# A change to a kernel

A Trainium2 kernel in raw Bass for eight cores. Each change is traced through the code before it is run; then its result is given, and at the end why.

## The inputs

From the reference program:

~~~python
kernel_name = 'mk_seq_preln_d1_jaxref_2048_92a719'
~~~

The reference program's inputs, by name, type and shape, before any split over the cores:

~~~text
L0_attn_x: float32 [8, 2048, 2048]
L0_attn_Wq: float32 [2048, 2048]
L0_attn_Wk: float32 [2048, 512]
L0_attn_Wv: float32 [2048, 512]
L0_attn_Wproj: float32 [2048, 2048]
L0_attn_q_gain: float32 [16]
L0_attn_q_A: float32 [2048, 16]
L0_attn_q_B: float32 [16, 2048]
L0_attn_k_A: float32 [2048, 16]
L0_attn_k_B: float32 [16, 512]
L0_attn_v_A: float32 [2048, 16]
L0_attn_v_B: float32 [16, 512]
L0_attn_p_A: float32 [2048, 16]
L0_attn_p_B: float32 [16, 2048]
L0_ffn_W_up: float32 [8192, 2048]
L0_ffn_W_gate: float32 [8192, 2048]
L0_ffn_W_down: float32 [2048, 8192]
~~~

## The kernel

This version passes the check below. Parts that the changes do not touch are left out, as marked.

~~~python
import numpy as np
from contextlib import ExitStack
import concourse.bass as bass
import concourse.mybir as mybir
from concourse.bass_utils import run_bass_kernel_spmd
F32 = mybir.dt.float32
BF16 = mybir.dt.bfloat16
I32 = mybir.dt.int32
AF = mybir.ActivationFunctionType
ALU = mybir.AluOpType
AX = mybir.AxisListType
B, T, D = 8, 2048, 2048
H, HKV, HD = 16, 4, 128
KV = HKV * HD
RANK = 16
DE = 8192
NT = T // 128
ND = D // 128
EPS_LN = 1e-5
EPS_RMS = float(np.finfo(np.float32).eps)
GAIN_MAX = 5.0
ENGS = ("sync", "gpsimd", "tensor", "vector", "scalar")
MAIN = {"tensor": "pe", "vector": "dv", "scalar": "ac", "gpsimd": "po"}
class Ctx:
    def __init__(self, handles):
        self.ops = {e: [] for e in ENGS}
        self.cnt = {}
        self.h = handles
        self.met = {}
    def new_sem(self, make, *names):
        for name in names:
            if name not in self.h:
                self.h[name] = make(name)
            self.cnt[name] = 0
    def wait(self, eng, *tokens):
        for tok in tokens:
            if tok is None:
                continue
            sem, tgt = tok
            assert 0 < tgt <= self.cnt[sem]
            if self.met.get((eng, sem), 0) >= tgt:
                continue
            self.met[eng, sem] = tgt
            h = self.h[sem]
            self.ops[eng].append(lambda e, h=h, tgt=tgt: e.wait_ge(h, tgt))
    def op(self, eng, fn, sem=None, inc=True):
        if not inc:
            self.ops[eng].append(fn)
            return None
        sem = sem or MAIN[eng]
        h = self.h[sem]
        self.cnt[sem] += 1
        self.ops[eng].append(lambda e, fn=fn, h=h: fn(e).then_inc(h, 1))
        return sem, self.cnt[sem]
    def dma(self, eng, sem, out, in_):
        h = self.h[sem]
        self.cnt[sem] += 16
        self.ops[eng].append(
            lambda e, o=out, i=in_, h=h: e.dma_start(
                out=o() if callable(o) else o, in_=i).then_inc(h, 16))
        return sem, self.cnt[sem]
    def now(self, sem):
        return (sem, self.cnt[sem]) if self.cnt[sem] else None
    def barrier(self):
        for eng in ENGS:
            self.wait(eng, *[self.now(s) for s in self.cnt if s not in ("gp", "gd")])
def make_consts():
    inv_freq = (1.0 / (np.float32(10000.0) **
                       (np.arange(0, 64, 2, dtype=np.float32) / np.float32(64.0))))
    freqs = np.arange(T, dtype=np.float32)[:, None] * inv_freq[None, :]
    def tiles(a):
        return np.ascontiguousarray(
            a.astype(np.float32).reshape(NT, 128, 32).transpose(1, 0, 2).reshape(128, 512))
# ... lines 74 to 79 left out
def build_program():
    nc = bass.Bass("TRN2", target_bir_lowering=False)
    C = make_consts()
    def inp(name, shape):
        return nc.dram_tensor(name, shape, F32, kind="ExternalInput").ap()
# ... lines 85 to 98 left out
    outT = nc.dram_tensor("outT", [D, T], F32, kind="ExternalOutput").ap()
    y_dram = nc.dram_tensor("y_scr", [4, 128, 16, 512], BF16, kind="Internal").ap()
    acc_d = nc.dram_tensor("acc_scr", [D, T], F32, kind="Internal").ap()
# ... lines 102 to 109 left out
    with ExitStack() as outer:
        def tensor(stack, make, name, shape, dt):
            if name not in made:
                made[name] = stack.enter_context(make(name, shape, dt))
            return made[name]
        def emit(general):
            ctx = Ctx(sems)
            ctx.new_sem(lambda n: outer.enter_context(nc.semaphore(n)),
# ... lines 118 to 126 left out
            def sbo(name, shape, dt):
                return tensor(outer, nc.sbuf_tensor, name, shape, dt)
# ... lines 129 to 152 left out
            def abs_load(slots, sems, frees):
                n = piece_next[0]
                if n >= len(pieces):
                    return
                piece_next[0] += 1
                mi, src, col = pieces[n]
                s = n % len(slots)
                wait("sync", frees[s])
                ld = dma("sync", sems[s], slots[s], src)
                pend.append((slots[s], col, ld, s))
            def abs_sum(eng, slots, sems, frees):
                buf, col, ld, s = pend.pop(0)
                wait(eng, ld)
                if eng == "scalar":
                    frees[s] = op("scalar", lambda e: e.activation(
                        buf, buf, AF.Abs, accum_out=pacc[:, col:col + 1]))
                else:
                    frees[s] = op("vector", lambda e: e.tensor_reduce(
                        pacc[:, col:col + 1], buf, AX.X, ALU.add, apply_absolute_value=True))
                abs_load(slots, sems, frees)
            frs = ExitStack()
            def sb(name, shape, dt):
                return tensor(frs, nc.sbuf_tensor, name, shape, dt)
            NCH = 12
# ... lines 177 to 197 left out
            NV = NT + 1
            vf_h = sb("vf", [128, NV * 128], F32)
            vf = vf_h[:].rearrange("p (t c) -> p t c", t=NV)
            wv = sb("wv", [128, NV], F32)
            NP_ = 8
            pr_h = sb("pring", [128, NP_ * 512], BF16)
            pr = [pr_h[:, i * 512:(i + 1) * 512] for i in range(NP_)]
            ss = sb("ss", [128, 8], F32)
            lss = sb("lss", [128, 8], F32)
            mq = sb("mq", [128, 8], F32)
            gv = sb("gv", [128, 20], F32)
            rden = sb("rden", [128, 4], F32)
            c1 = sb("c1", [128, 8], F32)
            t1s = [sb("t1a", [128, 4, 128], F32), sb("t1b", [128, 4, 128], F32)]
            ybs = [sb("yb0", [128, 4, 128], BF16), sb("yb1", [128, 4, 128], BF16),
                   sb("yb2", [128, 4, 128], BF16),
                   ya_h[:].rearrange("p (h c) -> p h c", h=4)]
            yst = [sb("yst0", [128, 4, 512], BF16), sb("yst1", [128, 4, 512], BF16)]
            pw_h = sb("pw", [128, 3 * 1024], F32)
            pw = [pw_h[:, i * 1024:(i + 1) * 1024] for i in range(3)]
            aq_h = sb("aq", [128, 1024], BF16)
            aq = aq_h[:, 0:768].rearrange("p (d r) -> p d r", d=ND)
            keep = sb("keep", [128, 128], BF16)
            neg = sb("neg", [128, 128], BF16)
            negt = sb("negt", [128, 128], BF16)
            dsh = aq_h[:].bitcast(F32).rearrange("p (h c) -> p h c", h=4)
            mx = sb("mx", [128, 20], F32)
            gn = sb("gn", [1, 16], F32)
            gflag = sb("gflag", [1, 2], I32)
# ... lines 227 to 231 left out
            G = tensor(frs, nc.psum_tensor, "gps", [128, 1536], F32)
            S = tensor(frs, nc.psum_tensor, "sps", [128, 1536], F32)
            Y = tensor(frs, nc.psum_tensor, "yps", [128, 1024], F32)
            TB = S[:, 1024:1536]
# ... lines 236 to 239 left out
            def rbank(i):
                return S[:, i * 512:(i + 1) * 512] if i < 3 else G[:, 1024:1536]
            def rbank_bf(i):
                return rbank(i).bitcast(BF16)
# ... lines 244 to 251 left out
            def load_w(g, c):
                i = (8 * g + c) % NCH
                wait("gpsimd", w_free[i])
                w_tok[g, c] = dma("gpsimd", "wc%d" % i, wch[i].rearrange("p d n -> p (d n)"),
                                  w_qkv[g, c])
# ... lines 257 to 260 left out
            def load_b(g):
                s = g % 2
                wait("gpsimd", zb, bm_free[s])
                dma("gpsimd", "bm%d" % s, bm[s][0:16, 0:512], b_q[:, g * 512:(g + 1) * 512])
                dma("gpsimd", "bm%d" % s, bm[s][16:32, 512:640], b_k[:, g * 128:(g + 1) * 128])
                bm_tok[g] = dma("gpsimd", "bm%d" % s, bm[s][32:48, 640:768],
                                b_v[:, g * 128:(g + 1) * 128])
# ... lines 268 to 293 left out
            TO = [0, 1, 2, 3, 15, 4, 14, 5, 13, 6, 12, 7, 11, 8, 10, 9]
# ... lines 295 to 317 left out
            def unit_banks(g, t):
                u = g * NT + TO.index(t)
                return (2 * u) % 3, (2 * u + 1) % 3
# ... lines 321 to 345 left out
            def unit_sq_q(g, t):
                bq, bk = unit_banks(g, t)
                wait("scalar", unit_tok[g, t, 0], sq_free)
                op("scalar", lambda e: e.activation(sq[:, 0:512], G[:, bq * 512:(bq + 1) * 512],
                                                    AF.Square))
            def unit_sq_k(g, t):
                bq, bk = unit_banks(g, t)
                vt = (g * NT + TO.index(t)) % NV
                assert vf_owner.get(vt) in y_posted
                vf_owner[vt] = g, t
                gk = G[:, bk * 512:bk * 512 + 256]
                wait("scalar", unit_tok[g, t, 1])
                unit_ready[g, t] = op("scalar", lambda e: e.activation(sq[:, 512:768], gk,
                                                                       AF.Square))
                wait("scalar", vf_free[vt])
                vf_tok[g, t] = op("scalar", lambda e: e.activation(
                    vf[:, vt, :], gk[:, 128:256], AF.Copy))
            def unit_ss(g, t):
                nonlocal sq_free, lss_free
                vt = (g * NT + TO.index(t)) % NV
                wait("vector", unit_ready[g, t], lss_free, mq_free)
                sq_free = op("vector", lambda e: e.reduce_sum(
                    ss[:, 0:6], sq[:].rearrange("p (h c) -> p h c", h=6), axis=AX.X))
                wait("vector", sq_free)
                m = op("vector", lambda e: e.tensor_scalar(ss[:, 6:7], ss[:, 5:6], 1e-24, None,
                                                           ALU.max))
                wait("vector", m, vf_free[vt])
                wv_tok[g, t] = op("vector", lambda e: e.reciprocal(wv[:, vt:vt + 1], ss[:, 6:7]))
                lss_free = wv_tok[g, t]
            def unit_ln(g, t):
                wait("scalar", sq_free, mq_free)
                a = op("scalar", lambda e: e.activation(lss[:, 0:5], ss[:, 0:5], AF.Ln,
                                                        bias=epsc[:, 1:2], scale=1.0))
                wait("scalar", a)
                unit_ready[g, t] = op("scalar", lambda e: e.activation(
                    lss[:, 0:5], lss[:, 0:5], AF.Exp, bias=0.0, scale=-0.5))
# ... lines 382 to 404 left out
            def unit_rot(g, t):
# ... lines 406 to 412 left out
                wait("gpsimd", cs2, qnd)
                wait("gpsimd", rab_free)
                op("gpsimd", lambda e: e.tensor_tensor(
                    ra.rearrange("p h (a c) -> p h a c", a=2), q4, cb, ALU.mult))
# ... lines 417 to 429 left out
            def unit_transpose(g, t, i, free):
                s = TO.index(t) % 2
                assert g == 0 or q_read[t] == g - 1
                out = rbank_bf(i)
                wait("tensor", cst, free, *unit_ready[g, t])
                for h in range(5):
                    tp = op("tensor", lambda e, h=h: e.transpose(
                        out[:, h * 128:(h + 1) * 128], qb[s][:, h, :], id_bf[:]))
                qb_free[s] = unit_end[0] = unit_ready[g, t] = tp
            def unit_evict(g, t, i):
                src = rbank_bf(i)
                wait("vector", unit_ready[g, t], qT_free[t], kv_free[g % 2])
                qT_tok[g, t] = op("vector", lambda e: e.tensor_copy(qT[:, t, :], src[:, 0:512]))
                kT_tok[g, t] = op("vector", lambda e: e.tensor_copy(
                    kT[g % 2][:, t * 128:(t + 1) * 128], src[:, 512:640]))
                return kT_tok[g, t]
# ... lines 446 to 449 left out
            def ln_load(j):
                s = j % 2
                wait("sync", x_free[s])
                rows = slice(TO[j] * 128, (TO[j] + 1) * 128)
                if s == 0:
                    ld = dma("sync", "xs0", xs[0], xb[rows, :])
                else:
                    dma("sync", "xs1", xs[1], xb[rows, 0:1024])
                    ld = dma("sync", "xs1", xs1b, xb[rows, 1024:2048])
                xl_tok[j] = ld
            def ln_halves(j):
                return ([xs[0][:, 0:1024], xs[0][:, 1024:2048]], [xs[1], xs1b])[j % 2]
            def ln_stats(j):
                halves = ln_halves(j)
                wait("vector", xl_tok[j], ln_mv[0])
                for k in range(4):
                    m = op("vector", lambda e, k=k: e.bn_stats(
                        st6[:, k, :], halves[k // 2][:, (k % 2) * 512:(k % 2 + 1) * 512]))
                wait("vector", m, ln_mv[1])
                return op("vector", lambda e: e.bn_aggr(mv[:, 0:2], st6[:]))
            def ln_rstd(m):
                wait("scalar", m)
                a = op("scalar", lambda e: e.activation(mv[:, 2:3], mv[:, 1:2], AF.Ln,
                                                        bias=epsc[:, 0:1], scale=1.0))
                wait("scalar", a)
                return op("scalar", lambda e: e.activation(mv[:, 3:4], mv[:, 2:3], AF.Exp,
                                                           bias=0.0, scale=-0.5))
            def ln_shift(a):
                wait("vector", a)
                ln_mv[0] = op("vector", lambda e: e.scalar_tensor_tensor(
                    mv[:, 4:5], mv[:, 0:1], -1.0, mv[:, 3:4], ALU.mult, ALU.mult))
            def ln_norm(j):
                s = j % 2
                halves = ln_halves(j)
                wait("scalar", ln_mv[0], xnb_free[s], xl_tok[j])
                for k in range(2):
                    a = op("scalar", lambda e, k=k: e.activation(
                        xnb[s][:, k * 1024:(k + 1) * 1024], halves[k], AF.Identity,
                        bias=mv[:, 4:5], scale=mv[:, 3:4]))
                ln_mv[1] = x_free[s] = a
                return a
# ... lines 491 to 508 left out
            def ln_lowrank(j, toks):
                nonlocal t_free
                js = slice(TO[j] * 128, (TO[j] + 1) * 128)
                wait("tensor", *toks)
                wait("tensor", t_free)
                for dt in range(ND):
                    tp = op("tensor", lambda e, dt=dt: e.matmul(
                        TB[0:48, 0:128], aq[:, dt, :], slabA[:, dt, js],
                        start=(dt == 0), stop=(dt == ND - 1)), inc=(dt == ND - 1))
                wait("vector", tp)
                t_free = xat_tok[TO[j]] = op("vector", lambda e: e.tensor_copy(
                    xat[:, js], TB[0:48, 0:128]))
# ... lines 521 to 567 left out
            NPAIR = len(pairs)
            PER = NPAIR // HKV
            LAG = 4
            ABS_A = 216
            W_LATE = 5
            def yts0():
                return made["xreg"][:, 0:4096].bitcast(BF16)
            def attention(general):
# ... lines 576 to 597 left out
                def turn():
                    ring.append(ring.pop(0))
                    return ring[-1]
                def due(queue, n):
                    for i, (slot, fn) in enumerate(queue):
                        if slot <= n:
                            queue.pop(i)
                            fn(n)
                            return True
                    return False
                def shift(n):
                    g, qt, _, _, _ = pairs[n]
                    bank = rbank(bank_of[n])
                    nch = qt // 4 + 1
                    wait("tensor", r_free[bank_of[n]], qT_tok[g, qt],
                         *[kT_tok[g, k] for k in range(qt + 1)])
                    last = ctx.now("gd")
# ... lines 615 to 640 left out
                def scores(n):
# ... lines 642 to 645 left out
                    bank = rbank(i)
                    wait("tensor", r_free[i], qT_tok[g, qt], kT_tok[g, kt], kT_tok[g, qt])
                    if general:
                        op("tensor", lambda e: e.matmul(
# ... lines 650 to 662 left out
                def soft(n):
                    g, qt, kt, first, last = pairs[n]
                    p = pr[n % NP_]
                    wait("scalar", s_tok[n], p_free[n % NP_])
                    a = op("scalar", lambda e: e.activation(
                        p, rbank(bank_of[n]), AF.Exp))
# ... lines 669 to 675 left out
                def weigh(n, slot):
# ... lines 677 to 681 left out
                    if first:
                        wait("tensor", y_free[y])
                    p = pr[n % NP_]
                    for h in range(4):
# ... lines 686 to 695 left out
                def y_place():
                    return len(y_of) % 2 if len(ring) == 4 else 0
                def y_start(g, qt, tp, slot):
# ... lines 699 to 702 left out
                    t1 = t1s[u % 2]
                    wait("vector", tp, *y_free)
                    m = op("vector", lambda e: e.reciprocal(
                        rden[:].rearrange("p (b h) -> p b h", b=2), Yv[y][:, :, :, 128]))
# ... lines 707 to 714 left out
                def late(slot, k):
                    return 2 * k if slot >= PER * (HKV - 1) else k
                def tm_read(slot):
                    for tile in open_tiles:
                        if tile[5] is y_reduce:
                            tile[1](slot)
                def y_product(tile, slot):
                    nonlocal tm_free
                    tm_read(slot)
                    g, qt, m = tile[2:5]
                    u = g * NT + TO.index(qt)
                    vb = vf[:, u % NV, :].unsqueeze(1).to_broadcast([128, 4, 128])
                    wait("gpsimd", m, vf_tok[g, qt], tm_free, rab_free)
                    tile[4] = op("gpsimd", lambda e: e.tensor_tensor(tm, t1s[u % 2][:], vb,
                                                                     ALU.mult))
                    tile[0] = slot + late(slot, 1)
                    tile[1] = lambda n: y_reduce(tile, n)
                    tile[5] = y_reduce
                def y_reduce(tile, slot):
# ... lines 734 to 737 left out
                    wait("vector", m, c_free[u % 2])
                    tm_free = rab_free = m = op("vector", lambda e: e.reduce_sum(c, tm,
                                                                                 axis=AX.X))
                    wait("vector", m, wv_tok[g, qt])
# ... lines 742 to 746 left out
                def y_finish(tile, slot):
                    nonlocal rab_free
                    g, qt, m = tile[2:5]
                    u = g * NT + TO.index(qt)
                    pos = u % 4
                    tm_read(slot)
                    if pos in yb_held:
                        yb_held[pos](slot)
                    y_posted.add((g, qt))
                    c = c1[:, u % 2 * 4:u % 2 * 4 + 4].unsqueeze(2).to_broadcast([128, 4, 128])
                    vb = vf[:, u % NV, :].unsqueeze(1).to_broadcast([128, 4, 128])
                    wait("gpsimd", m, rab_free)
                    m = op("gpsimd", lambda e: e.tensor_tensor(tm, vb, c, ALU.mult))
                    c_free[u % 2] = vf_free[u % NV] = m
                    wait("gpsimd", m, rd.get(pos))
                    m = op("gpsimd", lambda e: e.tensor_tensor(ybs[pos][:] if pos < 3 else ybs[pos],
                                                               t1s[u % 2][:], tm, ALU.add))
                    rab_free = t1_free[u % 2] = m
                    assert open_tiles.pop(0) is tile
                    def transpose(n):
                        if yb_held.get(pos) is transpose:
                            y_transpose(g, qt, m)
                    yb_held[pos] = transpose
                    for_bank.append((slot + late(slot, 3), transpose))
                def y_transpose(g, qt, yb_tok):
                    pos = (g * NT + TO.index(qt)) % 4
                    yb_held.pop(pos)
                    yb = ybs[pos]
                    i = turn()
                    out = rbank_bf(i)
                    wait("tensor", r_free[i], yb_tok)
                    for h in range(4):
                        tp = op("tensor", lambda e, h=h: e.transpose(
                            out[:, h * 128:(h + 1) * 128], yb[:, h, :], id_bf[:]))
                    rd[pos] = tp
                    next_slot.append(lambda: y_evict(g, qt, i, tp))
                def y_evict(g, qt, i, tp):
                    b, r = divmod(qt, 4)
                    k = (0, 0, 1, 1)[b]
                    wait("scalar", tp, ys_free[k], ys_first[0])
                    r_free[i] = op("scalar", lambda e: e.activation(
                        yst[k][:, :, r * 128:(r + 1) * 128],
                        rbank_bf(i)[:, 0:512].rearrange("p (h c) -> p h c", h=4), AF.Copy))
                    done = ys_done[b] = ys_done.get(b, 0) + 1
                    if done % 4 == 0:
                        wait("sync", r_free[i])
                        ys_free[k] = ys_tok[b] = dma(
                            "sync", "ys%d" % k, y_dram[b][:, 4 * g:4 * g + 4, :], yst[k][:])
                def place_unit(g, t):
                    i = turn()
                    unit_transpose(g, t, i, r_free[i])
                    def evict():
                        r_free[i] = unit_evict(g, t, i)
                    next_slot.append(evict)
                def unit_steps(g, t, part):
                    def do_qk(n):
                        unit_qk(g, t)
                        if (g, t) == (HKV - 1, TO[-1]):
                            ring.insert(0, 3)
                            r_free[3] = g_free[2]
                            y_free[1] = mq_read[0]
                        for_pool.append((n + 1, do_rot))
                    def do_rot(n):
                        tm_read(n)
                        unit_rot(g, t)
                        for_bank.append((n + 5, lambda m: place_unit(g, t)))
                    def do_ln(n):
                        unit_ln(g, t)
                        for_dve.insert(0, (n + 1, do_qk))
                    def do_ss(n):
                        unit_ss(g, t)
                        for_act.insert(0, (n + 1, do_ln))
                    def do_sq_k(n):
                        unit_sq_k(g, t)
                        for_dve.insert(0, (n + 1, do_ss))
                    if part == 0:
                        for_act.append((0, lambda n: unit_sq_q(g, t)))
                    else:
                        for_act.append((0, do_sq_k))
                def units():
                    for g in range(1, HKV):
                        for t in TO:
                            part = 0
                            for w in unit_mms(g, t):
                                if w:
                                    yield w
                                else:
                                    unit_steps(g, t, part)
                                    part += 1
                def tile_step(n, step):
                    for tile in open_tiles:
                        if tile[0] <= n and tile[5] is step:
                            tile[1](n)
                            return True
                    return False
                stream = units()
                done_mm, n_abs, n_av, bank_slot = 0, 0, 0, 0
                pw_args = (pw, ("pw0", "pw1", "pw2"), pw_free)
                for _ in range(3):
                    abs_load(*pw_args)
                UNIT_W = NT * 51
                n = -1
                while n < NPAIR or n_av < NPAIR or for_dve or for_bank or open_tiles or next_slot:
                    n += 1
                    g, r = divmod(n, PER)
                    if r == 0 and g < HKV - 1:
                        for c in range(8):
                            if (g + 1, c) not in w_tok:
                                load_w(g + 1, c)
                        load_b(g + 1)
                    if r == W_LATE and g + 2 < HKV:
                        for c in range(NCH - 8):
                            load_w(g + 2, c)
                    while next_slot:
                        next_slot.pop(0)()
                    if n < NPAIR:
                        scores(n)
                    if n >= bank_slot and due(for_bank, n):
                        bank_slot = n + 2
                    if g < HKV - 1:
                        want = UNIT_W * g + max(0, min(
                            UNIT_W, (r - W_LATE + 1) * UNIT_W // (PER - W_LATE)))
                        while done_mm < want:
                            done_mm += next(stream)
                    if g == HKV - 1:
                        for _ in stream:
                            pass
                    if n < NPAIR:
                        soft(n)
                    due(for_pool, n) or tile_step(n, y_finish) or tile_step(n, y_product)
# ... lines 877 to 883 left out
                    lag = 0
                    if n < NPAIR:
                        lag = (n * ABS_A // (3 * PER) if g < HKV - 1 else
                               ABS_A + (r + 1) * (256 - ABS_A) // PER) - n_abs
                    if not due(for_act, n) and lag > 0 and (g < HKV - 1 or lag > 2):
                        abs_sum("scalar", *pw_args)
                        n_abs += 1
                        lag -= 1
                    step = due(for_dve, n) or tile_step(n, y_reduce)
                    if lag > 0 and (not step or lag > 3):
                        abs_sum("vector", *pw_args)
                        n_abs += 1
# ... lines 896 to 898 left out
                    if n == PER * (HKV - 1) + 2:
                        wait("gpsimd", gemm_end[HKV - 1])
                        for i in range(16):
                            dma("gpsimd", "wp%d" % (i // 4), slabA_h[:, i * 2048:(i + 1) * 2048],
                                w_p[i])
                    if n == PER * (HKV - 1) + 90:
                        wait("sync", unit_end[0], ys_tok[0], kv_free[0])
                        yl_tok[0] = dma("sync", "yl0", yts0,
                                        y_dram[0].rearrange("p i t -> p (i t)"))
                while pend:
                    abs_sum("vector", *pw_args)
                assert not for_act and not for_pool and piece_next[0] == 256
                return [rab_free, p_free[(NPAIR - 1) % NP_], *ys_free, *pw_free,
                        *y_free, *r_free]
            start_at = {e: len(ctx.ops[e]) for e in ENGS}
            front_end = attention(general)
            end_at = {e: len(ctx.ops[e]) for e in ENGS}
            counts = {k: v for k, v in ctx.cnt.items() if k not in ("gp", "gd")}
            frs.close()
            def sk(name, shape, dt):
                return tensor(outer, nc.sbuf_tensor, name, shape, dt)
            slabB_h = sk("slabB", [128, ND * T], BF16)
            slabB = slabB_h[:].rearrange("p (s dt t) -> p s dt t", s=4, dt=ND)
            X = sk("xreg", [128, 18432], F32)
            ps = tensor(outer, nc.psum_tensor, "accps", [128, 4096], F32)
            def bank(i):
                return ps[:, i * 512:(i + 1) * 512]
            def xf(kb, n):
                return X[:, kb * 256:kb * 256 + n]
            def xh(kb, n):
                return X[:, kb * 256:kb * 256 + n // 2].bitcast(BF16)
            NB = 4
            PB = [0, 3, 1, 2]
# ... lines 932 to 937 left out
            accS, accQ = xf(68, 512), xf(70, 512)
            TBANK = [1, 2, 4, 5, 6]
            def xm(s, i):
                return places[(4 * s + i // 4) % 5][:, (i % 4) * 512:(i % 4 + 1) * 512]
            add_tok, apply_tok, sum_tok, sq_tok = {}, {}, {}, {}
            blk_end = [None] * NB
            stat_tok, rstd_tok, m2_free = [None] * NB, [None] * NB, [None] * NB
            xl_tok, xo_tok, mm_tok = {}, {}, {}
            tmp_free = [None, None]
            ya_bank_free = [None]
            ya_tok = [None]
            def load_y(s):
                wait("sync", *front_end)
                if s >= 2:
                    wait("sync", blk_end[s - 2])
                yl_tok[s] = dma("sync", "yl%d" % (s % 2), yts[s % 2]
                                .rearrange("p i t -> p (i t)"),
                                y_dram[PB[s]].rearrange("p i t -> p (i t)"))
            def load_x(s, g):
                n = 4 * s + g
                if n >= 5:
                    o, h = divmod(n - 5, 4)
                    wait("sync", apply_tok[o, 4 * h + 3], xo_tok[o, h], sq_tok[o, 4 * h + 3],
                         sum_tok[o, 4 * h + 3])
                wait("sync", *front_end)
                xl_tok[s, g] = dma(
                    "sync", "xl%d" % (n % 5), places[n % 5].rearrange("p (i t) -> p i t", i=4),
                    xT[g * 512:(g + 1) * 512, PB[s] * 512:(PB[s] + 1) * 512]
                    .rearrange("(i p) t -> p i t", p=128))
            def lowrank_y(s):
                wait("tensor", pab, yl_tok[s], ya_bank_free[0])
                for k in range(ND):
                    tp = op("tensor", lambda e, k=k: e.matmul(
                        bank(0)[0:48, :], pa[:, k, :], yts[s % 2][:, k, :],
                        start=(k == 0), stop=(k == ND - 1)), inc=(k == ND - 1))
                wait("scalar", tp, blk_end[s - 1] if s else None)
                ya_tok[0] = ya_bank_free[0] = op("scalar", lambda e: e.activation(
                    ya, bank(0)[0:48, :], AF.Copy))
            def proj_mm(s, i):
                n = s * ND + i
                bk = bank(TBANK[n % 5])
                if n >= 5:
                    wait("tensor", add_tok[divmod(n - 5, ND)])
                wait("tensor", ("wp%d" % (i // 4), 64), yl_tok[s])
                for k in range(ND):
                    op("tensor", lambda e, k=k: e.matmul(
                        bk, wpj[:, i, k, :], yts[s % 2][:, k, :],
                        start=(k == 0), stop=False), inc=False)
                wait("tensor", ya_tok[0])
                r = 32 * (i // 8)
                mm_tok[s, i] = op("tensor", lambda e: e.matmul(
                    bk, pb[r:r + 16, (i % 8) * 128:(i % 8 + 1) * 128], ya[r:r + 16, :],
                    start=False, stop=True))
                if i == ND - 1:
                    blk_end[s] = mm_tok[s, i]
            def proj_post(s, i):
                bk = bank(TBANK[(s * ND + i) % 5])
                g = i // 4
                x = xm(s, i)
                wait("vector", xl_tok[s, g], mm_tok[s, i])
                m = add_tok[s, i] = op("vector", lambda e: e.tensor_tensor(x, bk, x, ALU.add))
                wait("scalar", m)
                wait("gpsimd", m)
                if i == 0:
                    if s >= 1:
                        wait("scalar", stat_tok[s - 1])
                    a = op("scalar", lambda e: e.activation(accQ, x, AF.Square))
                else:
                    wait("scalar", sum_tok[s, i - 2] if i >= 3 else
                         (sum_tok[s - 1, ND - 1] if s else None))
                    a = op("scalar", lambda e: e.activation(sqs[i % 2], x, AF.Square))
                sq_tok[s, i] = a
                p = None
                if i == 1:
                    if s >= 1:
                        wait("gpsimd", stat_tok[s - 1], m2_free[s - 1])
                    p = op("gpsimd", lambda e: e.tensor_tensor(accS, xm(s, 0), x, ALU.add))
                elif i >= 2:
                    wait("gpsimd", sum_tok[s, i - 1])
                    p = op("gpsimd", lambda e: e.tensor_tensor(accS, accS, x, ALU.add))
                if i >= 1:
                    wait("gpsimd", a)
                    p = op("gpsimd", lambda e: e.tensor_tensor(accQ, accQ, sqs[i % 2], ALU.add))
                sum_tok[s, i] = p
                if i % 4 == 3:
                    wait("sync", m)
                    c = PB[s] * 512
                    xo_tok[s, g] = dma(
                        "sync", "xo%d" % ((4 * s + g) % 5),
                        acc_d[g * 512:(g + 1) * 512, c:c + 512]
                        .rearrange("(i p) t -> p i t", p=128),
                        places[(4 * s + g) % 5].rearrange("p (i t) -> p i t", i=4))
            def temps(s):
                if s < NB - 1:
                    return [late[:, 0:512], late[:, 512:1024]], late[:, 1024:1536]
                return sqs, accS
            def stats(s):
                m2 = temps(s)[1]
                wait("tensor", sum_tok[s, ND - 1], sq_tok[s, ND - 1], jm_set)
                wait("tensor", apply_tok[s - 1, ND - 1] if s else None, *front_end)
                s1 = op("tensor", lambda e: e.matmul(
                    bank(3), jm_f[:], accS, start=True, stop=True))
                stat_tok[s] = op("tensor", lambda e: e.matmul(
                    bank(7), jm_f[:], accQ, start=True, stop=True))
                wait("scalar", s1, *front_end)
                a = op("scalar", lambda e: e.activation(m2, bank(3), AF.Square))
                wait("vector", a, stat_tok[s])
                m = op("vector", lambda e: e.tensor_tensor(m2, bank(7), m2, ALU.subtract))
                wait("scalar", m)
                a = op("scalar", lambda e: e.activation(m2, m2, AF.Ln, bias=epsc[:, 0:1],
                                                        scale=1.0))
                wait("scalar", a)
                rstd_tok[s] = m2_free[s] = op("scalar", lambda e: e.activation(
                    bank(7), m2, AF.Exp, bias=0.0, scale=-0.5))
            def apply(s, i):
                tp = temps(s)[0][i % 2]
                wait("vector", rstd_tok[s], sum_tok[s, ND - 1], tmp_free[i % 2],
                     blk_end[s] if s == NB - 1 else None)
                m = op("vector", lambda e: e.tensor_tensor(tp, xm(s, i), bank(3), ALU.subtract))
                wait("vector", m)
                tmp_free[i % 2] = apply_tok[s, i] = op("vector", lambda e: e.tensor_tensor(
                    slabB[:, s, i, :], tp, bank(7), ALU.mult))
# ... lines 1060 to 1077 left out
            SA, SB, SC = xf(0, 2048), xf(16, 2048), xf(32, 2048)
# ... lines 1079 to 1081 left out
            NC, CE = 4, 16
# ... lines 1083 to 1089 left out
            NPAN = len(panels)
            MI = {"down": 0, "up": 1, "gate": 2}
# ... lines 1092 to 1100 left out
            def panel_src(k):
                kind, c, j = panels[k]
                if kind == "up":
                    return w_up[c * CE + j]
                if kind == "gate":
                    return w_gate[c * CE + j]
                return w_down[c * ND + j]
            def place(k):
                return 0 if k < 3 else (k - 2) % 3
            def load_panel(k):
                s = place(k)
                if k == 0:
                    wait("sync", blk_end[2])
                elif k < 3:
                    wait("sync", quant_tok[k - 1])
                elif k == 3:
                    wait("sync", blk_end[3])
                elif k == 4:
                    wait("sync", apply_tok[3, 15], xo_tok[3, 3])
                else:
                    wait("sync", quant_tok[k - 3])
                load_tok[k] = dma("sync", "ld%d" % s, (SA, SB, SC)[s], panel_src(k))
            def quant(k):
                src, t = (SA, SB, SC)[place(k)], tern[k % 3]
                mi = MI[panels[k][0]]
                wait("vector", load_tok[k])
                if k < 2:
                    wait("vector", blk_end[2])
                elif k == 2:
                    wait("vector", blk_end[3])
                else:
                    wait("vector", pan_tok[k - 3][3])
                m = op("vector", lambda e: e.tensor_scalar(
                    t, src, scl[:, 8 + mi:9 + mi], None, ALU.is_lt))
                wait("vector", m)
                quant_tok[k] = op("vector", lambda e: e.scalar_tensor_tensor(
                    t, src, scl[:, 4 + mi:5 + mi], t, ALU.is_gt, ALU.subtract))
            def load_acc(c, d):
                n = c * ND + d
                s = n % 3
                wait("gpsimd", *acc_free[s])
                if c >= 1:
                    wait("gpsimd", as_tok[n - ND])
                al_tok[n] = dma("gpsimd", "al%d" % s, accs[s], acc_d[d * 128:(d + 1) * 128, :])
            def mm_panel(k, tcs=(0, 1, 2, 3), before=()):
                kind, c, j = panels[k]
                s = k % 3
                st_ = (k % 2) * 4
                wait("tensor", quant_tok[k])
                for tc in tcs:
                    if k >= 2:
                        wait("tensor", evict[k - 2][tc])
                    elif st_ + tc in TBANK:
                        n = TBANK.index(st_ + tc)
                        wait("tensor", add_tok[3, 11 + (n - 59) % 5])
                    if tc == 3:
                        wait("tensor", *before)
                    for dt in range(16):
                        if kind == "down" and j == 0 and dt == 15:
                            wait("tensor", hid_last[tc])
                        mov = hid[:, dt, tc * 512:(tc + 1) * 512] if kind == "down" else \
                            slabB[:, tc, dt, :]
                        pan_tok[k][tc] = op("tensor", lambda e, tc=tc, dt=dt, mov=mov: e.matmul(
                            bank(st_ + tc), tern[s][:, dt * 128:(dt + 1) * 128], mov,
                            start=(dt == 0), stop=(dt == 15)), inc=(dt == 15))
            def evict_panel(k, tcs=(0, 1, 2, 3)):
                kind, c, j = panels[k]
                st_ = (k % 2) * 4
                for tc in tcs:
                    cs = slice(tc * 512, (tc + 1) * 512)
                    ds = slice(PB[tc] * 512, (PB[tc] + 1) * 512)
                    if kind == "up":
                        wait("scalar", pan_tok[k][tc], silu_used[tc])
                        evict[k][tc] = op("scalar", lambda e, tc=tc, cs=cs: e.activation(
                            silu[:, cs], bank(st_ + tc), AF.Silu, scale=scl[:, 1:2]))
                    elif kind == "gate":
                        wait("vector", pan_tok[k][tc], evict[k - 1][tc])
                        evict[k][tc] = op("vector", lambda e, tc=tc, cs=cs: e.tensor_tensor(
                            hid[:, j, cs], silu[:, cs], bank(st_ + tc), ALU.mult))
                        silu_used[tc] = hid_last[tc] = evict[k][tc]
                    else:
                        n = c * ND + j
                        a = n % 3
                        if tc == 0:
                            wait("vector", al_tok[n])
                        wait("vector", pan_tok[k][tc])
                        evict[k][tc] = op("vector", lambda e, tc=tc, ds=ds:
                                          e.scalar_tensor_tensor(
                                              accs[a][:, ds], bank(st_ + tc), scl[:, 12:13],
                                              accs[a][:, ds], ALU.mult, ALU.add))
                if kind == "down":
                    n = c * ND + j
                    a = n % 3
                    dst = outT if c == NC - 1 else acc_d
                    wait("gpsimd", evict[k][3])
                    as_tok[n] = dma("gpsimd", "as%d" % a, dst[j * 128:(j + 1) * 128, :], accs[a])
                    acc_free[a] = [as_tok[n]]
                    if n + 2 < NC * ND:
                        load_acc(*divmod(n + 2, ND))
            down_next = [0]
            down_pend = []
            def down_load():
                i = down_next[0]
                down_next[0] += 1
                s = i % 3
                wait("sync", *acc_free[s])
                down_pend.append((i, s, dma("sync", "pw%d" % s, accs[s], w_down[i])))
            def down_sum():
                i, s, ld = down_pend.pop(0)
                wait("scalar", ld)
                a = op("scalar", lambda e: e.activation(accs[s], accs[s], AF.Abs,
                                                        accum_out=pacc[:, i:i + 1]))
                acc_free[s] = [a]
            for g in range(4):
                load_x(0, g)
            load_y(1)
            load_x(1, 0)
            early = []
            for s in range(NB):
                if 1 <= s < NB - 1:
                    load_y(s + 1)
                lowrank_y(s)
                if s == 0:
                    for i in range(3):
                        proj_mm(s, i)
                        proj_post(s, i)
                else:
                    for i in range(3):
                        proj_mm(s, i)
                    stats(s - 1)
                    for i in range(ND):
                        apply(s - 1, i)
                        if i == 3:
                            load_x(s, 1)
                            proj_post(s, 0)
                        elif i == 7:
                            load_x(s, 2)
                            proj_post(s, 1)
                            proj_post(s, 2)
                            proj_mm(s, 3)
                            proj_mm(s, 4)
                        elif i == 11:
                            load_x(s, 3)
                            proj_post(s, 3)
                            proj_mm(s, 5)
                    if s + 1 < NB:
                        load_x(s + 1, 0)
                    proj_post(s, 4)
                    proj_post(s, 5)
                for i in range(3 if s == 0 else 6, ND):
                    proj_mm(s, i)
                    proj_post(s, i)
                    if s == 0 and i == 8:
                        up_s = finish_scale(1, 64, 128, bank(0))
                        gate_s = finish_scale(2, 192, 128, bank(0))
                        ya_bank_free.append(gate_s)
                    if s == NB - 1 and i in (6, 9, 12):
                        if early:
                            quant(len(early) - 1)
                        load_panel(len(early))
                        early.append(i)
            load_panel(3)
            mm_panel(0, (0, 1))
            stats(NB - 1)
            mm_panel(0, (2,))
            mm_panel(1, (0, 1, 2))
            for i in range(8):
                apply(NB - 1, i)
            quant(2)
            for i in range(8, ND):
                apply(NB - 1, i)
            ln2_done = apply_tok[NB - 1, ND - 1]
            xo_last = [xo_tok[NB - 1, g] for g in range(4)]
            acc_free[:] = [[ln2_done, *xo_last] for _ in range(3)]
            evict_panel(0, (0, 1, 2))
            wait("tensor", ln2_done)
            mm_panel(0, (3,))
            mm_panel(1, (3,))
            evict_panel(0, (3,))
            evict_panel(1)
            DOWN_AT = 28
            for k in range(NPAN):
                if 4 <= k + 3 < NPAN:
                    load_panel(k + 3)
                if 3 <= k + 2 < NPAN:
                    quant(k + 2)
                before = ()
                if k == DOWN_AT:
                    wait("tensor", evict[k - 2][3])
                    m = finish_scale(0, 0, 64, bank((k % 2) * 4 + 3))
                    before = (op("vector", lambda e: e.tensor_tensor(
                        scl[:, 12:13], scl[:, 2:3], scl[:, 0:1], ALU.mult)),)
                    load_acc(0, 0)
                    load_acc(0, 1)
                if k >= 2:
                    mm_panel(k, before=before)
                    evict_panel(k)
                while down_next[0] < min(64, (k + 1) * 64 // (DOWN_AT - 2)):
                    down_load()
                    if len(down_pend) > 2:
                        down_sum()
                if k == DOWN_AT - 2:
                    while down_pend:
                        down_sum()
            ctx.barrier()
            return ctx.ops, start_at, end_at, counts, gflag[0:1, 0:1], gfl
        fast, f0, f1, f_cnt, flag, flag_set = emit(False)
        full, g0, g1, g_cnt, _, _ = emit(True)
        assert f_cnt == g_cnt and f0 == g0
        for e in ENGS:
            assert len(fast[e]) - f1[e] == len(full[e]) - g1[e]
        def run(eng):
            def body(e):
# ... lines 1314 to 1337 left out
def _group_major(wq, wk, wv):
    w = np.concatenate([wq.reshape(D, 4, 512), wk.reshape(D, 4, 128),
                        wv.reshape(D, 4, 128)], axis=2)
    return np.ascontiguousarray(
        w.reshape(8, 2, 128, 4, 768).transpose(3, 0, 2, 1, 4).reshape(4, 8, 128, 1536))
def _panels_in(w):
    return np.ascontiguousarray(
        w.reshape(64, 128, 16, 128).transpose(0, 3, 2, 1).reshape(64, 128, 2048))
def _panels_down(w):
    return np.ascontiguousarray(
        w.reshape(16, 128, 4, 16, 128).transpose(2, 0, 4, 3, 1).reshape(64, 128, 2048))
# ... lines 1349 to 1374 left out
~~~

## The check

Each version is built for the chip and then run in the instruction-level simulator with its race detector on. The run must end, and the outputs must be finite and agree with the reference within bounds. A version can fail by a data race, a semaphore race, a deadlock, NaN or inf, wrong values, a read of memory that it has not written, or a refusal by the build. The simulator fills memory that was never written with NaN and refuses most reads of bytes that still belong to an earlier tile.

## Change 1, to the kernel above

~~~diff
--- before.py
+++ after.py
@@ -209,9 +209,8 @@
             rden = sb("rden", [128, 4], F32)
             c1 = sb("c1", [128, 8], F32)
             t1s = [sb("t1a", [128, 4, 128], F32), sb("t1b", [128, 4, 128], F32)]
-            ybs = [sb("yb0", [128, 4, 128], BF16), sb("yb1", [128, 4, 128], BF16),
-                   sb("yb2", [128, 4, 128], BF16),
-                   ya_h[:].rearrange("p (h c) -> p h c", h=4)]
+            ybs = [ya_h[:].rearrange("p (h c) -> p h c", h=4),
+                   *(sb("yb%d" % i, [128, 4, 128], BF16)[:] for i in range(3))]
             yst = [sb("yst0", [128, 4, 512], BF16), sb("yst1", [128, 4, 512], BF16)]
             pw_h = sb("pw", [128, 3 * 1024], F32)
             pw = [pw_h[:, i * 1024:(i + 1) * 1024] for i in range(3)]
@@ -759,7 +758,7 @@
                     m = op("gpsimd", lambda e: e.tensor_tensor(tm, vb, c, ALU.mult))
                     c_free[u % 2] = vf_free[u % NV] = m
                     wait("gpsimd", m, rd.get(pos))
-                    m = op("gpsimd", lambda e: e.tensor_tensor(ybs[pos][:] if pos < 3 else ybs[pos],
+                    m = op("gpsimd", lambda e: e.tensor_tensor(ybs[pos],
                                                                t1s[u % 2][:], tm, ALU.add))
                     rab_free = t1_free[u % 2] = m
                     assert open_tiles.pop(0) is tile
@@ -846,7 +845,7 @@
                     abs_load(*pw_args)
                 UNIT_W = NT * 51
                 n = -1
-                while n < NPAIR or n_av < NPAIR or for_dve or for_bank or open_tiles or next_slot:
+                while n < NPAIR or n_av < NPAIR:
                     n += 1
                     g, r = divmod(n, PER)
                     if r == 0 and g < HKV - 1:
@@ -908,10 +907,26 @@
                 while pend:
                     abs_sum("vector", *pw_args)
                 assert not for_act and not for_pool and piece_next[0] == 256
-                return [rab_free, p_free[(NPAIR - 1) % NP_], *ys_free, *pw_free,
-                        *y_free, *r_free]
+                while next_slot:
+                    next_slot.pop(0)()
+                while open_tiles:
+                    open_tiles[0][1](n)
+                ring[:] = [0]
+                early = [rab_free, p_free[(NPAIR - 1) % NP_], *pw_free]
+                banks = [y_free[1], y_free[1], r_free[3], None, r_free[1], r_free[2],
+                         y_free[0], y_free[0]]
+                def last_transpose():
+                    pos = next(iter(yb_held))
+                    yb_held[pos](n)
+                    next_slot.pop(0)()
+                    return len(yb_held)
+                def front_done():
+                    assert not yb_held
+                    return [*early, *ys_free, *r_free, *rd.values()]
+                return early, banks, last_transpose, front_done
             start_at = {e: len(ctx.ops[e]) for e in ENGS}
-            front_end = attention(general)
+            front_early, front_bank, last_transpose, front_done = attention(general)
+            front_end = [None]
             end_at = {e: len(ctx.ops[e]) for e in ENGS}
             counts = {k: v for k, v in ctx.cnt.items() if k not in ("gp", "gd")}
             frs.close()
@@ -947,7 +962,7 @@
             ya_bank_free = [None]
             ya_tok = [None]
             def load_y(s):
-                wait("sync", *front_end)
+                wait("sync", *front_early)
                 if s >= 2:
                     wait("sync", blk_end[s - 2])
                 yl_tok[s] = dma("sync", "yl%d" % (s % 2), yts[s % 2]
@@ -959,13 +974,13 @@
                     o, h = divmod(n - 5, 4)
                     wait("sync", apply_tok[o, 4 * h + 3], xo_tok[o, h], sq_tok[o, 4 * h + 3],
                          sum_tok[o, 4 * h + 3])
-                wait("sync", *front_end)
+                wait("sync", *(front_end if n else front_early))
                 xl_tok[s, g] = dma(
                     "sync", "xl%d" % (n % 5), places[n % 5].rearrange("p (i t) -> p i t", i=4),
                     xT[g * 512:(g + 1) * 512, PB[s] * 512:(PB[s] + 1) * 512]
                     .rearrange("(i p) t -> p i t", p=128))
             def lowrank_y(s):
-                wait("tensor", pab, yl_tok[s], ya_bank_free[0])
+                wait("tensor", pab, yl_tok[s], ya_bank_free[0], front_bank[0])
                 for k in range(ND):
                     tp = op("tensor", lambda e, k=k: e.matmul(
                         bank(0)[0:48, :], pa[:, k, :], yts[s % 2][:, k, :],
@@ -978,6 +993,8 @@
                 bk = bank(TBANK[n % 5])
                 if n >= 5:
                     wait("tensor", add_tok[divmod(n - 5, ND)])
+                else:
+                    wait("tensor", front_bank[TBANK[n]])
                 wait("tensor", ("wp%d" % (i // 4), 64), yl_tok[s])
                 for k in range(ND):
                     op("tensor", lambda e, k=k: e.matmul(
@@ -1211,18 +1228,26 @@
                 a = op("scalar", lambda e: e.activation(accs[s], accs[s], AF.Abs,
                                                         accum_out=pacc[:, i:i + 1]))
                 acc_free[s] = [a]
-            for g in range(4):
-                load_x(0, g)
+            load_x(0, 0)
             load_y(1)
-            load_x(1, 0)
             early = []
             for s in range(NB):
                 if 1 <= s < NB - 1:
                     load_y(s + 1)
                 lowrank_y(s)
                 if s == 0:
-                    for i in range(3):
+                    left = 1
+                    for i in range(5):
                         proj_mm(s, i)
+                        if i >= 1 and left:
+                            left = last_transpose()
+                    while left:
+                        left = last_transpose()
+                    front_end[:] = front_done()
+                    for g in range(1, 4):
+                        load_x(0, g)
+                    load_x(1, 0)
+                    for i in range(5):
                         proj_post(s, i)
                 else:
                     for i in range(3):
@@ -1247,7 +1272,7 @@
                         load_x(s + 1, 0)
                     proj_post(s, 4)
                     proj_post(s, 5)
-                for i in range(3 if s == 0 else 6, ND):
+                for i in range(5 if s == 0 else 6, ND):
                     proj_mm(s, i)
                     proj_post(s, i)
                     if s == 0 and i == 8:
@@ -1264,20 +1289,21 @@
             stats(NB - 1)
             mm_panel(0, (2,))
             mm_panel(1, (0, 1, 2))
-            for i in range(8):
+            evict_panel(0, (0, 1, 2))
+            for i in range(4):
                 apply(NB - 1, i)
             quant(2)
-            for i in range(8, ND):
+            mm_panel(2, (0, 1, 2))
+            for i in range(4, ND):
                 apply(NB - 1, i)
+            evict_panel(1, (0, 1, 2))
             ln2_done = apply_tok[NB - 1, ND - 1]
             xo_last = [xo_tok[NB - 1, g] for g in range(4)]
             acc_free[:] = [[ln2_done, *xo_last] for _ in range(3)]
-            evict_panel(0, (0, 1, 2))
             wait("tensor", ln2_done)
             mm_panel(0, (3,))
             mm_panel(1, (3,))
             evict_panel(0, (3,))
-            evict_panel(1)
             DOWN_AT = 28
             for k in range(NPAN):
                 if 4 <= k + 3 < NPAN:
@@ -1292,8 +1318,10 @@
                         scl[:, 12:13], scl[:, 2:3], scl[:, 0:1], ALU.mult)),)
                     load_acc(0, 0)
                     load_acc(0, 1)
+                if k == 1:
+                    evict_panel(1, (3,))
                 if k >= 2:
-                    mm_panel(k, before=before)
+                    mm_panel(k, (3,) if k == 2 else (0, 1, 2, 3), before=before)
                     evict_panel(k)
                 while down_next[0] < min(64, (k + 1) * 64 // (DOWN_AT - 2)):
                     down_load()
~~~

### Trace

1. Hunks in order.
 - `ybs`: position 0 is now `ya_h`; positions 1 to 3 are `yb0..yb2`. The add in `y_finish` drops its case split.
 - The attention loop ends at `n_av == NPAIR`. The tail drains `next_slot` and `open_tiles`, sets `ring[:] = [0]`, and returns `early`, `banks`, `last_transpose`, `front_done`.
 - `load_y` and `load_x(0,0)` wait on `front_early`; other `load_x` calls wait on `front_end`.
 - `lowrank_y` and the first five `proj_mm` wait on `front_bank`.
 - Block 0 issues five `proj_mm`, interleaves the leftover transposes, then fills `front_end`, loads x and posts.
 - Panels: `evict_panel(0,(0,1,2))` and `quant(2)` move up, `mm_panel(2,(0,1,2))` is early, and tc 3 of panels 1 and 2 is finished in the loop.

2. `ybs` types. Positions 1 to 3 are built with `[:]`, and position 0 is a rearranged AP. `yb[:, h, :]` in `y_transpose` and `ybs[pos]` in `y_finish` both fit an AP. Sizes are unchanged.

3. Which tiles are left? The order `TO` ends 11, 8, 10, 9, so u = 60..63 sit in positions 0..3. A group has PER = 136 pairs, the sum of qt+1. If tiles follow `TO`, qt 11 ends about 9+11+10 = 30 slots before the last pair. Late steps cost 2 slots and the transpose 6 more, so position 0 is transposed inside the loop. The leftovers are position 3 and perhaps 2 (or 1). `left = 1` and the first call therefore find a held entry.

4. Drain. The first open tile goes product, reduce, finish; `y_finish` pops it. `tm_read` forces a pending reduction before `tm` is overwritten. Position 3's earlier holder, u = 59, is long gone, so no transpose is emitted in the drain and `next_slot` stays empty. Each `last_transpose` appends exactly one evict and pops it.

5. Could `for_dve` still hold a `y_start` at exit? `weigh` and `y_start` are partly left out, so the printed text does not show whether the start goes through `next_slot` (drained), directly, or `for_dve`. An entry due in the same slot is taken by `due(for_dve, n)`. This is not settled; no printed line shows an entry lost. Unit entries in `for_dve` are finished a few slots after `stream` ends in group 3.

6. PSUM map: G, S and Y take 3+3+2 = 8 banks, so G is banks 0-2, S 3-5, Y 6-7. `banks` says: 0 and 1 `y_free[1]` (Y's second place becomes legal once `y_free[1] = mq_read[0]`), 2 `r_free[3]` (`G[:, 1024:1536]`), 3 None, 4 and 5 `r_free[1]`, `r_free[2]`, 6 and 7 `y_free[0]`. This matches `rbank`. Transposes after exit use only ring entry 0, bank 3, and `TBANK` is [1,2,4,5,6], so nothing shares bank 3. The second transpose waits `r_free[0]` from the first evict.

7. `front_done` drops `y_free`. Bank 7 is first written by `stats(0)` on TensorE. That queue already waited `front_bank[6]` = `y_free[0]` in `proj_mm(0,4)`. Bank 3 in `stats` waits `front_end`, which holds `r_free`. Ordered.

8. `ya` write. `lowrank_y(0)` writes `ya` on ScalarE after `tp`. Readers of position 0 are transposes earlier on TensorE; the Trainium skill's TensorE page says matmuls start and complete in program order, so `tp` covers them. Had `ya_h` stayed at position 3, a held tile would be overwritten; the reorder avoids that.

9. `load_y(1)` reads `y_dram[3]` without `ys_free`. Is the group 3 store of block 3 finished? It is issued after tile 12 (index 10). The evict of tile 11 (index 12, block 2, k = 1) does `wait("scalar", tp, ys_free[k], ...)`, which is that very store. ScalarE's later exp of the last pair feeds the last `weigh`, whose token is `p_free[(NPAIR-1) % NP_]`, in `early`. The chain closes. Blocks 1 and 2 are read by `load_y(2)` and `load_y(3)`, after SP has waited `front_end` with final `ys_free`.

10. SP order: `load_x(0,0)`, `load_y(1)`, then the last `ys1` store, then the other loads. The first two wait only on attention tokens, so no cycle. ScalarE runs the `ya` copy and then the evicts; the posts come later. `proj_mm(0,5)` waits `add_tok[0,0]`, already emitted.

11. SBUF overlay: `places[0]`, `yts[1]`, `accQ`, `sqs` and `accS` may be written before the last transpose or store ends. `xl_tok[0,0]` no longer carries `ys_free`. Panel code gives `places[0]` = kb 32..39 (`load_panel(4)` waits `xo_tok[3,3]`, n = 15, 15 % 5 = 0, before SC), bytes 98304..106496 past slabB's base. What lies there depends on left-out sizes. The known run is vf 8704, pring 8192, t1 4096, yb 3072, yst 8192, pw 12288. `early` names exactly the last users of pring, t1/vf and pw. A `yst` under kb 64..71 (from 131072) would be a race, but cannot be shown from these lines.

12. `emit` twice: leftovers are emitted after `end_at` in both variants with the same tokens, so tail lengths agree.

13. Panels. `evict_panel(0,(0,1,2))` is on ScalarE, and no ScalarE instruction lay between its old and new place: same queue. `evict_panel(1,(0,1,2))` stays after all applies on VectorE. `quant(2)` now precedes apply 4..7, which read place 3. Its only waits are `load_tok[2]`, `blk_end[3]`, so the move rests on `tern[2]` not lying over place 3.

14. `mm_panel(2,(0,1,2))` writes banks 0-2 after `evict[0][tc]`, emitted earlier. `quant(3)` waits `pan_tok[0][3]`, emitted. At k = 1 `evict_panel(1,(3,))` follows; at k = 2 `quant(4)` waits `pan_tok[1][3]`, then tc 3 uses bank 3 after `evict[0][3]`. `evict_panel(2)` needs `silu_used[3]`, set at k = 1. `mm_panel(3)` needs `evict[1][3]`, present. TensorE's wait for `ln2_done` depends on VectorE applies, which need `rstd_tok[3]`, `sum_tok[3, 15]`, `tmp_free` and `blk_end[3]`, all emitted earlier. No cycle.

15. Weighing. The riskiest visible access is the `y_dram[3]` read in `load_y(1)`, closed by the ScalarE wait on `ys_free[k]` and the `p_free` token. What stays open is the hidden SBUF overlay (a race if wrong) and the hidden start of the last tile. No printed line leads to a failure, so a pass is forecast.

Verdict before the run: it passes the check (chance of passing: 77 in 100).

### Result

The version passed the check. It also gave the right result on a Trainium2 chip.

## Why change 1 passed

A near version failed with a data race:

~~~text
RaceCondition: Single-core race (core 0)
WRITE(ya) without proper synchronization with prior op WRITE(ya) which is Activation instruction #1168, but this WRITE is only synchronized with Activation instructions through #1167.
Prior Instruction I-43716 : ACT Activation out=[dt.bfloat16@ya_set:[[512, 48], [1, 512]]] in=[dt.float32@accps_set:[[4096, 48], [1, 512]], 0, 1, 0] func=ActivationFunctionType.Copy  update:S[ac]++1
Current Instruction I-2590 :  PL TensorTensor out=[dt.bfloat16@ya_set:[[512, 128], [1, 512]]] in=[dt.float32@t1b_set:[[512, 128], [1, 512]], dt.float32@rab_set:[[640, 128], [1, 512]]] op=AluOpType.add  update:S[po]++1
~~~

From that version to this one:

~~~diff
--- before.py
+++ after.py
@@ -210,7 +210,6 @@
             c1 = sb("c1", [128, 8], F32)
             t1s = [sb("t1a", [128, 4, 128], F32), sb("t1b", [128, 4, 128], F32)]
-            ybs = [sb("yb0", [128, 4, 128], BF16), sb("yb1", [128, 4, 128], BF16),
-                   sb("yb2", [128, 4, 128], BF16),
-                   ya_h[:].rearrange("p (h c) -> p h c", h=4)]
+            ybs = [ya_h[:].rearrange("p (h c) -> p h c", h=4),
+                   *(sb("yb%d" % i, [128, 4, 128], BF16)[:] for i in range(3))]
             yst = [sb("yst0", [128, 4, 512], BF16), sb("yst1", [128, 4, 512], BF16)]
             pw_h = sb("pw", [128, 3 * 1024], F32)
@@ -760,5 +759,5 @@
                     c_free[u % 2] = vf_free[u % NV] = m
                     wait("gpsimd", m, rd.get(pos))
-                    m = op("gpsimd", lambda e: e.tensor_tensor(ybs[pos][:] if pos < 3 else ybs[pos],
+                    m = op("gpsimd", lambda e: e.tensor_tensor(ybs[pos],
                                                                t1s[u % 2][:], tm, ALU.add))
                     rab_free = t1_free[u % 2] = m
~~~

The easiest place to break is `ya`, which is both a tile buffer in `ybs` and the output of the `AF.Copy` in `lowrank_y`. The loop now ends at `n_av == NPAIR`, so the transposes of the last tiles are issued by `last_transpose`, after `lowrank_y(0)`. In block 0 that copy waits only `tp`, since the `blk_end` argument is `None` there. Its matmuls wait `front_bank[0]`, not the Pool add of a tile still held.

The near version kept `ya_h` at position 3. The last tile is u = 63, in position 3 and in `t1b` (63 % 2 = 1). The message names that pair: the ACT copy from `accps` into `ya`, and the Pool add of `t1b` into `ya`, ordered only through ACT #1167 while the copy is #1168.

Here `ybs = [ya_h[:]...` gives `ya` to position 0, last used by u = 60. Thirty pairs follow that tile, so its transpose is already in the TensorE queue. That transpose waits `yb_tok`, the copy waits a later matmul, and the TensorE page of the Trainium skill has matmuls complete in program order. This orders the Pool write, the transpose read and the copy.

Before the change the loop ran until `for_bank` and `open_tiles` were empty, so every transpose preceded `lowrank_y(0)`. The deciding rule is in the code: no tile in `ya` may be unfinished or untransposed when `lowrank_y(0)` is issued.

The trace in hindsight. The forecast was right. Steps 3 and 8 decided it: u = 60 to 63 sit in positions 0 to 3, 9 + 11 + 10 = 30 slots follow tile 11, and step 8 names the fault the near version shows. Step 8 speaks of a held tile being overwritten; the message shows the same conflict as two unordered writes. Step 5 rested on the partly left-out `weigh` and `y_start`, and step 11 on left-out buffer placements. The pass settles both for the simulator: no tile start was lost and no overlay race was reported. The correct result on the chip agrees, though it does not by itself prove the ordering.

To carry over. When the end of one phase is deferred into the next, list each buffer that both phases write, and check that the tile rotation leaves none of the deferred tiles in it, or that the next phase's write waits for them.
